# A change to a kernel

A Trainium2 kernel in raw Bass. Each change is traced through the code before it is run; then its result is given, and at the end why.

## The inputs

From the reference program:

~~~python
kernel_name = 'mk_xattn_ffn_d1_seqx_r2_26bdc1'
~~~

The reference program's inputs, by name, type and shape:

~~~text
x: float32 [8, 224, 512]
ctx_1024: float32 [8, 750, 512]
L0_xattn_wq: float32 [512, 512]
L0_xattn_bq: float32 [512]
L0_xattn_wk: float32 [512, 512]
L0_xattn_bk: float32 [512]
L0_xattn_wv: float32 [512, 512]
L0_xattn_bv: float32 [512]
L0_xattn_wo: float32 [512, 512]
L0_xattn_bo: float32 [512]
L0_ffn_w_gate: float32 [1408, 512]
L0_ffn_w_up: float32 [1408, 512]
L0_ffn_w_down: float32 [512, 1408]
~~~

## The kernel

This version passes the check below. Parts that the changes do not touch are left out, as marked.

~~~python
from contextlib import ExitStack
import concourse.bass as bass
from concourse import mybir
F32 = mybir.dt.float32
F32R = mybir.dt.float32r
ALU = mybir.AluOpType
ACT = mybir.ActivationFunctionType
AX = mybir.AxisListType
P = 128
B, SQ, D = 8, 224, 512
SK = 750
H = 16
DK = D // H
KC = D // P
HG = P // DK
G = H // HG
UNITS = B * G
STACK = 3 * DK + 2
# ... lines 19 to 29 left out
SLICES = ((0, 512), (512, 512), (1024, 384))
W_ITEMS = 3 * FC
# ... lines 32 to 44 left out
def wait(eng, sem, value):
    if not isinstance(value, int) or value > 0:
        eng.wait_ge(sem, value)
def load_recips(sp, recip_s, att_r, rows, r_in):
    by_place = recip_s.rearrange("(c j) q -> j c q", j=HG)
# ... lines 50 to 53 left out
def scale_att(nc, pool, s, t):
# ... lines 55 to 59 left out
    nc.gpsimd.tensor_tensor(s.att_r[:, :, :], s.att_r[:, :, :], s.bv[:, :, None].to_broadcast((P, KC, P)),
                            ALU.add).then_inc(s.att_scaled, 1)
class Shared:
    def __init__(self, nc, ctx):
        def sb(name, shape, dt=F32):
            return ctx.enter_context(nc.sbuf_tensor(name, shape, dt))
        def sem(name):
            return ctx.enter_context(nc.semaphore(name))
        self.identity, self.wt = sb("identity", [P, P]), sb("wt", [P, W_BATCH, 512])
        self.xb, self.bo, self.x2, self.y = [self.wt[:, n, :] for n in range(4)]
# ... lines 70 to 72 left out
        ctx_buf, ks_buf = sb("ctx_buf", [P, 2 * KC * SK], F32R), sb("ks_buf", [P, G // 2 * HG * SK], F32R)
        self.ctx_hi, self.ctx_lo = [ctx_buf[:, n * KC * SK:(n + 1) * KC * SK].rearrange(
# ... lines 75 to 80 left out
        self.early_kstack = ks_buf[0:STACK, :].rearrange("p (g h s) -> p g h s", g=G // 2, h=HG)
        self.kept_hi = ks_buf[:, 0:KEPT_ITEMS * D].rearrange("p (n c q) -> p n c q", c=KC, q=P)
        self.att_lo = sb("att_lo", [P, KC, P], F32R)
        self.att_r, self.bv = sb("att_r", [P, KC, P]), sb("bv_sb", [P, KC])
# ... lines 85 to 93 left out
        self.o_done, self.x2_ready, self.x2_stored = sem("o_done"), sem("x2_ready"), sem("x2_stored")
        self.stats_ready, self.var_ready = sem("stats_ready2"), sem("var_ready2")
# ... lines 96 to 101 stand in the diff
        if end <= 8:
            return self.kept_hi[:, first:end]
# ... lines 104 to 108 left out
def load_att(sp, s, att_s, recip_s, rows):
    sp.dma_start(s.att_lo[:, :, :].bitcast(F32), att_s[:, bass.ds(rows, P)].rearrange(
        "(c p) q -> p c q", p=P)).then_inc(s.att_in, 16)
    load_recips(sp, recip_s, s.att_r, rows, s.r_in)
def add_bias(nc, pool, s, t):
    pool.wait_ge(s.x_in, t * 16 + 16)
    nc.gpsimd.tensor_tensor(s.xb[:, :], s.xb[:, :], s.bo[:, :], ALU.add).then_inc(s.xb_ready, 1)
# ... lines 116 to 118 left out
def attention_lo(nc, dve, s, t):
    dve.wait_ge(s.att_hi_ready, t + 1)
    nc.vector.tensor_tensor(s.att_lo[:, :, :], s.att_r[:, :, :], s.att_hi[:, :, :].bitcast(F32),
                            ALU.subtract).then_inc(s.att_lo_ready, 1)
# ... lines 123 to 133 left out
def normalise(nc, dve, s, t):
# ... lines 135 to 137 left out
    nc.vector.tensor_scalar(s.y[:, :], s.x2[:, :], s.mv[:, 0:1], s.rstd[:, :], ALU.subtract, ALU.mult
# ... lines 139 to 144 left out
def turned_lo(nc, dve, s, group, bank, hi, lo):
    dve.wait_ge(s.T_hi_ready, group + 1)
    n = lo.shape[1]
    nc.vector.tensor_tensor(lo, bank[:, 0:n * P].rearrange("p (c q) -> p c q", c=n), hi.bitcast(F32),
                            ALU.subtract).then_inc(s.T_lo_ready, 1)
def weights_lo(nc, dve, s, k, hi, lo):
    dve.wait_ge(s.w_hi_ready, k + 1)
    nc.vector.tensor_tensor(lo, lo.bitcast(F32), hi.bitcast(F32), ALU.subtract).then_inc(s.w_lo_ready, 1)
# ... lines 153 to 161 left out
class Quantiser:
    def __init__(self, nc, sb, sem, tag, width, slots, bmax=None):
# ... lines 164 to 201 left out
    def codes(self, dve, n, mag, width, c0=0):
# ... lines 203 to 207 left out
        self.nc.vector.scalar_tensor_tensor(out=code, in0=mag, scalar=FLOOR, in1=code, op0=ALU.max,
                                            op1=ALU.subtract).then_inc(self.code_ready, 1)
# ... lines 210 to 215 left out
def make_identity(pool, identity, ready, before=0):
    pool.memset(identity[:, :], 0.0).then_inc(ready, 1)
# ... lines 218 to 226 stand in the diff
        def sem(name):
# ... lines 228 to 233 stand in the diff
        bq_sb = sb("bq_sb", [P, G])
        xt, xn = sb("xt", [QT, X_SLOTS, 2, D]), [sb("xn", [QT, 2, D]), wt[0:QT, 2:4, :]]
# ... lines 236 to 240 left out
        t_banks = [ctx.enter_context(nc.psum_tensor(f"t_bank0{i}", [P, 512], F32)) for i in range(2)]
        q_banks = [ctx.enter_context(nc.psum_tensor(f"q_bank{i}", [P, 512], F32)) for i in range(4)]
        w_bank = ctx.enter_context(nc.psum_tensor("w_bank", [P, 512], F32))
# ... lines 244 to 249 left out
        x_loaded = [sem(f"x_loaded{i}") for i in range(X_SLOTS)]
        stats_ready, std_ready, rstd_ready, xn_ready = (
# ... lines 252 to 260 stand in the diff
                          ).then_inc(q_stored[b % 2], 16)
        @block.sync
        def _(sp):
# ... lines 264 to 266 left out
                sp.dma_start(xt[:, b % X_SLOTS], xv[b]).then_inc(x_loaded[b % X_SLOTS], 16)
            load_x(0)
# ... lines 269 to 274 stand in the diff
                sp.dma_start(wraw_kv[:, k - 1], w.rearrange("(c p) n -> p c n", p=P)).then_inc(w_loaded[k], 16)
                load_x(k + 2)
            sp.dma_start(item[:, :], w_items[0]).then_inc(item_loaded, 16)
            sp.dma_start(ctx_raw[:, :, :], ctxT[0].rearrange("(c p) s -> p c s", p=P)
                         ).then_inc(first_ctx_loaded, 16)
            for b in range(B):
                if 5 <= b + X_SLOTS < B:
                    load_x(b + X_SLOTS)
                if b == B - 1:
                    sp.wait_ge(item_copied, 1)
                    sp.dma_start(w_s[0], w_T[:, :, :]).then_inc(item_stored, 16)
# ... lines 286 to 290 left out
        @block.gpsimd
        def _(pool):
            pool.memset(eps[:, :], EPS).then_inc(eps_ready, 1)
            pool.wait_ge(eps_ready, 1)
            make_identity(pool, identity, identity_ready)
            pool.wait_ge(identity_ready, 2)
            for g in range(G // 2):
                for h in range(HG):
                    wait(pool, stack_ready, g * HG + h)
                    pool.memset(early_kstack[96:STACK, g, h, :].bitcast(F32), 1.0).then_inc(stack_ready, 1)
            pool.wait_ge(stack_ready, G // 2 * HG)
            def weights_lo(n):
# ... lines 303 to 309 stand in the diff
            for n in range(KC + 2, 2 * KC):
                weights_lo(n)
            quant.values(pool, 0, 0, item[:, :], 512)
            for c in range(2, KC):
                pool.wait_ge(ctx_hi_ready, c + 1)
                nc.gpsimd.tensor_tensor(ctx_lo[:, c, :], ctx_raw[:, c, :], ctx_hi[:, c, :].bitcast(F32),
                                        ALU.subtract).then_inc(ctx_lo_ready, 1)
        @block.scalar
        def _(act):
# ... lines 319 to 328 left out
            def weights_hi(b):
                for n in (2 * b, 2 * b + 1):
                    k, c = divmod(n, KC)
                    act.wait_ge(w_loaded[k + 1], 16)
                    nc.scalar.activation((wk_hi, wv_hi)[k][:, c, :], wraw_kv[:, k, c], ACT.Copy
# ... lines 334 to 343 left out
            for b in range(B):
# ... lines 345 to 348 left out
                if b == B - 1:
                    act.wait_ge(item_T, 1)
                    nc.scalar.activation(w_T[:, :, :], w_bank[:, :].rearrange("p (c q) -> p c q", c=KC), ACT.Copy
                                         ).then_inc(item_copied, 1)
                for g in range(G):
                    act.wait_ge(q_done, G * b + g + 1)
                    if g == 0:
                        wait(act, q_stored[b % 2], 32 * (b // 2))
# ... lines 357 to 365 left out
                if b == B - 2:
                    act.wait_ge(first_ctx_loaded, 16)
                    for c in range(KC):
                        nc.scalar.activation(ctx_hi[:, c, :], ctx_raw[:, c, :], ACT.Copy
                                             ).then_inc(ctx_hi_ready, 1)
        @block.vector
        def _(dve):
            def norm(b):
# ... lines 374 to 385 left out
                for t in range(2):
                    nc.vector.tensor_scalar(xn[b % 2][:, t, :], xt[:, s, t, :], mv[:, t, 0:1],
                                            rstd[:, t:t + 1], ALU.subtract, ALU.mult
                                            ).then_inc(xn_ready, 1)
            def x_lo(b):
                for t in range(2):
                    dve.wait_ge(xT_hi_ready, 2 * b + t + 1)
                    s = slice(t * QT, (t + 1) * QT)
                    nc.vector.tensor_tensor(
                        xT_lo[:, b % 2, :, s],
                        t_banks[t][:, 0:KC * QT].rearrange("p (c q) -> p c q", c=KC),
                        xT_hi[:, b % 2, :, s].bitcast(F32), ALU.subtract).then_inc(xT_lo_ready, 1)
            norm(0)
            for c in range(KC):
                dve.wait_ge(wq_hi_ready, c + 1)
                nc.vector.tensor_tensor(wq_lo[:, c], wraw_q[:, c], wq_hi[:, c].bitcast(F32),
                                        ALU.subtract).then_inc(wq_lo_ready, 1)
# ... lines 403 to 405 left out
            for b in range(B):
# ... lines 407 to 410 left out
                if b == B - 1:
                    for c in range(2):
                        dve.wait_ge(ctx_hi_ready, c + 1)
                        nc.vector.tensor_tensor(ctx_lo[:, c, :], ctx_raw[:, c, :],
                                                ctx_hi[:, c, :].bitcast(F32), ALU.subtract
                                                ).then_inc(ctx_lo_dve, 1)
                for g in range(G):
                    dve.wait_ge(q_hi_ready, G * b + g + 1)
                    nc.vector.scalar_tensor_tensor(
                        out=qst_lo[:, b % 2, g, :], in0=q_banks[g][:, 0:SQ], scalar=bq_sb[:, g:g + 1],
                        in1=qst_hi[:, b % 2, g, :].bitcast(F32), op0=ALU.add, op1=ALU.subtract
                    ).then_inc(q_lo_ready, 1)
                if b == 2:
                    dve.wait_ge(item_loaded, 16)
# ... lines 425 to 427 left out
        @block.tensor
        def _(pe):
            def turn_x(b):
                for t in range(2):
                    pe.wait_ge(xn_ready, 2 * b + t + 1)
                    wait(pe, xT_lo_ready, 2 * b + t - 1)
                    for c in range(KC):
                        last = nc.tensor.transpose(t_banks[t][:, c * QT:(c + 1) * QT],
                                                   xn[b % 2][:, t, c * P:(c + 1) * P],
                                                   identity[0:QT, 0:QT])
# ... lines 438 to 440 left out
            for b in range(B):
                if 1 < b + 1 < B:
                    turn_x(b + 1)
                if b == B - 1:
                    pe.wait_ge(quant.value_ready, 1)
                    for c in range(KC):
                        last = nc.tensor.transpose(w_bank[:, c * P:(c + 1) * P], item[:, c * P:(c + 1) * P],
                                                   identity[:, :])
                    last.then_inc(item_T, 1)
# ... lines 450 to 465 left out
def unit_plan(g, last):
# ... lines 467 to 490 left out
    for op in main[:end]:
        plan.append(op)
        if op[0] in ("max", "scores"):
# ... lines 494 to 496 left out
                plan += [fill for n, fill in enumerate(fills) if slot == LAST_SLOTS[g][n]]
            else:
# ... lines 499 to 506 stand in the diff
        def sem(name):
            return ctx.enter_context(nc.semaphore(name))
        ctx_hi, ctx_lo, early_kstack = s.ctx_hi, s.ctx_lo, s.early_kstack
# ... lines 510 to 516 stand in the diff
        ones = sb("ones", [CH, DK])
        warm = sb("warm", [CH, 1])
        mx = sb("mx", [QT, 2 * HG])
# ... lines 520 to 523 left out
        max_banks = ctx.enter_context(nc.psum_tensor("max_banks", [P, 2, 2, 512], F32))
        score_banks = [ctx.enter_context(nc.psum_tensor(f"score_bank{i}", [P, 512], F32))
                       for i in range(2)]
# ... lines 527 to 533 stand in the diff
        k_stacked = [sem(f"k_stacked{i}") for i in range(G)]
        first_k_stacked = [sem(f"first_k_stacked{j}") for j in range(HG)]
        q_stacked = [sem(f"q_stacked{i}") for i in range(G)]
        m_stacked = [sem(f"m_stacked{i}") for i in range(G)]
        tile_done, max_ready = sem("tile_done"), sem("max_ready")
# ... lines 539 to 545 stand in the diff
        items_loaded, wT_ready = sem("items_loaded"), sem("wT_ready")
        wT_stored = [sem("wT_stored0"), sem("wT_stored1")]
        HALF = NCH // 2
# ... lines 549 to 554 left out
        def kstack(g):
            return (early_kstack, late_kstack)[g // 2][:, g % 2]
# ... lines 557 to 572 left out
        def ctx_lo_count(b, c):
            return b * 2 + (c - 1)
        def batches(fori, batch):
            batch(0, False)
# ... lines 577 to 583 stand in the diff
                    eng.dma_start(kstack(g)[r * DK:(r + 1) * DK, j, :].bitcast(F32),
                                  part[j * DK:(j + 1) * DK, g % 2, :].bitcast(F32)
                                  ).then_inc(by_head[j] if by_head else k_stacked[g], 16)
# ... lines 587 to 593 stand in the diff
                        "b (j i) q -> i (b j) q", i=DK)
                    sp.dma_start(qstack[r * DK:(r + 1) * DK, g, :, :].bitcast(F32), src
                                 ).then_inc(q_stacked[g], 16)
            def stack_m(g):
                for r, row in enumerate((row_hi, row_lo)):
                    dst = qstack[96 + r:97 + r, g, :, :].rearrange("o h (t q) -> o (h t) q", t=2)
                    sp.dma_start(dst.bitcast(F32), row[:, :].bitcast(F32)).then_inc(m_stacked[g], 16)
            def load_items(b):
                sp.dma_start(wt[:, :, :], w_items[bass.ds(b * W_BATCH + 1, W_BATCH)].rearrange(
                    "n p c -> p n c")).then_inc(items_loaded, 16)
            def load_early():
                sp.wait_ge(ctx_lo_ready, ctx_lo_count(B - 1, KC - 1))
                sp.dma_start(s.wo_raw, woT.rearrange("(c p) n -> p c n", p=P)).then_inc(s.wo_loaded, 16)
                sp.dma_start(s.bv[:, :], bv).then_inc(s.bv_loaded, 16)
                for k in range(2):
                    sp.wait_ge(att_stored[k], 64 * (B - 1))
                sp.dma_start(s.att_lo[:, :, :].bitcast(F32), att_s[:, 0:P].rearrange(
                    "(c p) q -> p c q", p=P)).then_inc(s.att_in, 16)
                sp.dma_start(recips[:, :], sums_s[:, 0:EARLY_SUMS].rearrange(
                    "h (s q) -> h s q", s=HEAD_ROWS)).then_inc(sums_in, 16)
            def store_recips():
                sp.wait_ge(recips_ready, 1)
                sp.dma_start(recip_s[:, 0:EARLY_SUMS].rearrange(
                    "h (s q) -> h s q", s=HEAD_ROWS), recips[:, :]).then_inc(recips_stored, 16)
            def load_late(g):
                if g == 0:
                    sp.wait_ge(recips_stored, 16)
                    load_recips(sp, recip_s, s.att_r, 0, s.r_in)
                elif g == 1:
                    sp.dma_start(s.xb[:, :], x[0:P, :]).then_inc(s.x_in, 16)
                    sp.dma_start(s.bo[:, :], bo[None, :].to_broadcast((P, D))).then_inc(s.bo_loaded, 16)
                    sp.wait_ge(v_ready, NCH * B)
                    for k in range(EARLY_GROUPS):
                        first, end = W_GROUPS[k]
                        sp.dma_start(s.early_items(first, end).bitcast(F32),
                                     w_s[first:end].rearrange("n p c q -> p n c q")
                                     ).then_inc(s.w_loaded[k], 16)
                elif g == 2:
                    sp.wait_ge(s.o_done, 1)
                    load_att(sp, s, att_s, recip_s, P)
                    sp.wait_ge(s.x2_ready, 1)
                    sp.dma_start(x2_s[0:P, :], s.x2[:, :]).then_inc(s.x2_stored, 16)
                    sp.dma_start(s.xb[:, :], x[P:2 * P, :]).then_inc(s.x_in, 16)
            def store_att(bb, g, ready):
                sp.wait_ge(att_ready, ready)
                sp.dma_start(att_s[g * P:(g + 1) * P, bass.ds(bb, SQ)], att[:, g % 2, 0:SQ]
                             ).then_inc(att_stored[g % 2], 16)
                sp.dma_start(sums_s[g * HG:(g + 1) * HG, bass.ds(bb, SQ)], att[0:P:DK, g % 2, SQ:2 * SQ]
                             ).then_inc(att_stored[g % 2], 16)
            sp.wait_ge(item_stored, 16)
            load_items(0)
            sp.wait_ge(q_stored[0], 32 * (B // 2))
            sp.wait_ge(q_stored[1], 32 * (B // 2 - 1) + 16 * 4)
# ... lines 647 to 657 left out
            def batch(b, last):
                snap = (lambda v: v) if isinstance(b, int) else sp.snap
# ... lines 660 to 665 left out
                if not last:
                    sp.wait_ge(ctx_lo_ready, snap(ctx_lo_count(b, KC - 1)))
                    if isinstance(b, int) and b == 0:
                        sp.wait_ge(ctx_lo_dve, 2)
                    sp.dma_start(ctx_raw[:, :, :], ctx_v[bass.ds(next_b, 1)].rearrange(
# ... lines 671 to 708 left out
        def _(pool):
            pool.memset(ones[:, :], 1.0).then_inc(const_ready, 1)
            pool.wait_ge(const_ready, 1)
            def split_ctx(b):
                pool.wait_ge(ctx_lo_dve, b * 2 + 2)
                for c in range(2, KC):
                    pool.wait_ge(ctx_hi_ready, b * KC + (c + 1))
                    nc.gpsimd.tensor_tensor(ctx_lo[:, c, :], ctx_raw[:, c, :],
                                            ctx_hi[:, c, :].bitcast(F32), ALU.subtract
                                            ).then_inc(ctx_lo_ready, 1)
# ... lines 719 to 732 left out
            pool.wait_ge(q_stored[0], 32 * (B // 2))
            pool.wait_ge(q_stored[1], 32 * (B // 2 - 1) + 16 * 4)
            for g in range(G // 2):
                for h in range(HG):
                    wait(pool, ones_ready, g * HG + h)
                    pool.memset(late_kstack[96:STACK, g, h, :].bitcast(F32), 1.0).then_inc(ones_ready, 1)
            pool.wait_ge(ones_ready, G // 2 * HG)
            def batch(b, last):
                quant.ratios(pool, b * W_BATCH, 0, wt[:, 0, :], 512)
                wait(pool, pv_done, b * G)
# ... lines 743 to 749 left out
                for g in range(1, G):
# ... lines 751 to 759 left out
                    pool.wait_ge(pv_done, b * G + g)
# ... lines 761 to 767 left out
        def _(act):
            def split_ctx(b):
                wait(act, ctx_loaded, b * 16)
                for c in range(KC):
                    nc.scalar.activation(ctx_hi[:, c, :], ctx_raw[:, c, :], ACT.Copy
                                         ).then_inc(ctx_hi_ready, 1)
            def k_hi(g, bank, hh):
                k0, keys = K_HALVES[hh]
                nc.scalar.activation(kT_hi[:, g % 2, k0:k0 + keys], side_banks[bank][:, 0:keys],
                                     ACT.Identity, bias=bk_sb[:, g:g + 1]).then_inc(k_hi_ready, 1)
            def take_products(before, g, b_stored, bank):
                act.wait_ge(pv_done, before + 1)
                wait(act, att_stored[g % 2], b_stored * 64 + 32 * (g // 2))
                nc.scalar.activation(att[:, g % 2, :], side_banks[bank][:, 0:2 * SQ], ACT.Copy
                                     ).then_inc(att_ready, 1)
# ... lines 783 to 795 left out
            act.wait_ge(bk_loaded, 16)
# ... lines 797 to 871 left out
        def _(dve):
            def split_ctx(b):
                for c in range(2):
                    dve.wait_ge(ctx_hi_ready, b * KC + (c + 1))
                    nc.vector.tensor_tensor(ctx_lo[:, c, :], ctx_raw[:, c, :],
                                            ctx_hi[:, c, :].bitcast(F32), ALU.subtract
                                            ).then_inc(ctx_lo_dve, 1)
# ... lines 879 to 884 left out
            def last_sums(part):
# ... lines 886 to 888 left out
                if part == 0:
                    dve.wait_ge(pv_done, UNITS - 1)
# ... lines 891 to 896 left out
            def output_weights_lo(c):
                dve.wait_ge(wo_hi_ready, c + 1)
                nc.vector.tensor_tensor(s.wo_lo[:, c, :], s.wo_raw[:, c, :], s.wo_hi[:, c, :].bitcast(F32),
                                        ALU.subtract).then_inc(wo_lo_ready, 1)
# ... lines 901 to 906 left out
            def row_rest(V):
                dve.wait_ge(row_hi_ready, V + 1)
                nc.vector.scalar_tensor_tensor(out=row_lo[:, :], in0=max_turned, scalar=-1.0,
                                               in1=row_hi[:, :].bitcast(F32), op0=ALU.mult,
                                               op1=ALU.subtract).then_inc(mrow_ready, 1)
            def k_lo(g, bank, hh, count):
                dve.wait_ge(k_hi_ready, count)
                k0, keys = K_HALVES[hh]
                nc.vector.scalar_tensor_tensor(out=kT_lo[:, g % 2, k0:k0 + keys],
# ... lines 916 to 918 left out
                                               op0=ALU.add, op1=ALU.subtract).then_inc(k_split, 1)
            dve.wait_ge(bk_loaded, 16)
# ... lines 921 to 931 left out
            def batch(b, last):
                for g in range(G):
                    plan, pieces = plans[g, last]
                    if g == 0:
                        dve.wait_ge(items_loaded, b * 16 + 16)
                        quant.scales(dve, b * W_BATCH, 0, wt[:, 0, :], 512)
                    for op, *at in plan:
# ... lines 939 to 965 left out
                        elif op == "scores" and g == 0 and at[1] == 1:
                            h = at[0]
                            quant.codes(dve, b * W_BATCH + h, wt[:, h, :], 512)
                            if h + 1 < W_BATCH:
                                quant.scales(dve, b * W_BATCH + (h + 1), (h + 1) % 2, wt[:, h + 1, :], 512)
# ... lines 971 to 986 left out
        @block.tensor
        def _(pe):
            def max_scores(V, g, h, t):
                wait(pe, max_ready, V * (2 * HG) + (2 * h + t - 1))
                for s, k0 in enumerate((0, SK - KH)):
                    last = nc.tensor.matmul(max_banks[0:QT, t, s, 0:KH],
                                            qstack[0:96, g, h, t * QT:(t + 1) * QT],
# ... lines 994 to 1003 left out
            def scores(b, g, h, cp):
                wait(pe, probs_ready, b * (G * PAIRS) + (PAIRS * g + HALF * h + cp - 1))
                for k in range(2):
                    c = 2 * cp + k
                    last = nc.tensor.matmul(score_banks[(HALF * h + cp) % 2][0:CH, k * SQ:(k + 1) * SQ],
                                            kstack(g)[0:STACK, h, c * CH:(c + 1) * CH],
                                            qstack[0:STACK, g, h, :],
# ... lines 1011 to 1021 stand in the diff
                    (wk_hi[:, c, g * P:(g + 1) * P], wk_lo[:, c, g * P:(g + 1) * P],
                     ctx_hi[:, c, k0:k0 + keys], ctx_lo[:, c, k0:k0 + keys])],
                    start=c == 0, stop=c == KC - 1)
            def project_v(n, bank, c):
                s = slice(n * CH, (n + 1) * CH)
                return split_products(nc, side_banks[bank][0:CH, :], [
                    (ctx_hi[:, c, s], ctx_lo[:, c, s], wv_hi[:, c, :], wv_lo[:, c, :])],
                    start=c == 0, stop=c == KC - 1)
            def turn_maxima(V):
                pe.wait_ge(max_ready, V * (2 * HG) + 2 * HG)
                wait(pe, mrow_ready, V)
                nc.tensor.transpose(max_turned, mx[:, :], identity[0:QT, 0:QT]
                                    ).then_inc(mT_done, 1)
            def first_keys(V, hh, c):
                if c == 0:
                    wait(pe, k_split, 2 * V + hh - 1)
                if V == 0 and hh == 0:
                    context_ready(0, c)
# ... lines 1040 to 1045 stand in the diff
                        first_keys(V, hh, c)
            pe.wait_ge(q_stacked[0], 16 * Q_DMAS)
# ... lines 1048 to 1052 left out
            pe.wait_ge(const_ready, 1)
# ... lines 1054 to 1056 left out
            def batch(b, last):
                for g in range(G):
# ... lines 1059 to 1061 left out
                    left[before] = (att_ready, b * G + g)
# ... lines 1063 to 1067 left out
                    for op, *at in plan:
                        if op == "max":
                            max_scores(b * G + (g + 1), (g + 1) % G, *at)
                        elif op == "scores":
# ... lines 1072 to 1074 left out
                            if isinstance(b, int) and b == 0 and g == 2 and h == 0 and cp == 0:
                                pe.wait_ge(ones_ready, G // 2 * HG)
                            scores(b, g, h, cp)
                        elif op == "fill":
# ... lines 1079 to 1101 left out
                            elif kind == "Y":
                                pe.wait_ge(quant.value_ready, Y_ITEM + 1)
                                for c in range(KC):
                                    last_mm = nc.tensor.transpose(
                                        side_banks[bank][:, c * P:(c + 1) * P],
                                        s.y[:, c * P:(c + 1) * P], identity[:, :])
                                last_mm.then_inc(s.T_done, 1)
                                continue
                            else:
                                pe.wait_ge(quant.value_ready, b * W_BATCH + (k + 1))
                                for c in range(KC):
                                    last_mm = nc.tensor.transpose(
                                        side_banks[bank][:, c * P:(c + 1) * P],
                                        wt[:, k, c * P:(c + 1) * P], identity[:, :])
# ... lines 1116 to 1152 left out
                    last_mm.then_inc(pv_done, 1)
                    if has_early(g, last):
# ... lines 1155 to 1161 stand in the diff
        def sem(name):
            return ctx.enter_context(nc.semaphore(name))
        late_hi = sb("late_hi", [P, W_ITEMS - KEPT_ITEMS, KC, P], F32R)
        late_lo = sb("late_lo", [P, W_ITEMS - EARLY_ITEMS, KC, P], F32R)
        identity, w_loaded = s.identity, s.w_loaded
# ... lines 1167 to 1177 left out
        gu_banks = ctx.enter_context(nc.psum_tensor("gu_banks", [P, 2, 2, 512], F32))
        o_bank = ctx.enter_context(nc.psum_tensor("o_bank", [P, 512], F32))
        t_banks = [ctx.enter_context(nc.psum_tensor(f"t_bank{i}", [P, 512], F32)) for i in range(2)]
        d_bank = ctx.enter_context(nc.psum_tensor("d_bank", [P, 512], F32))
# ... lines 1182 to 1198 left out
        def number(i):
            return isinstance(i, int)
        def has_o(i):
            return not number(i) or i + 2 < NT
        def has_gu(i):
            return not number(i) or 0 <= i + 1 < NT
        def has_d(i):
            return not number(i) or i >= 0
        def has_next(i):
            return not number(i) or i + 3 < NT
        def h_item(i):
            return i * 2 + (1 if not number(i) or i < NT - 1 else 0)
# ... lines 1211 to 1217 left out
        def h_group(i, n):
            return i * 4 + (n + (2 if not number(i) or i < NT - 1 else 1))
        def y_group(i):
            return i * 4 + 5 if has_d(i) else i + 2
        def h_bank(i, n):
            return h_group(i, n) % 2 if number(i) else n % 2
        def y_bank(i):
            return y_group(i) % 2 if number(i) else 1
        def steps(fori, step, last_steps):
# ... lines 1227 to 1229 left out
                for par in range(2):
                    step(k * 2 + par, par)
# ... lines 1232 to 1238 stand in the diff
                first, end = W_GROUPS[k]
                sp.dma_start(lo_items(first, end).bitcast(F32),
                             w_s[first:end].rearrange("n p c q -> p n c q")
# ... lines 1242 to 1244 left out
            for k in range(2):
                sp.wait_ge(s.att_stored[k], 32 * UNITS // 2)
            sp.dma_start(last_recips[:, :], sums_s[:, EARLY_SUMS:].rearrange(
                "h (s q) -> h s q", s=HEAD_ROWS)).then_inc(last_sums_in, 16)
            def step(i, par):
                snap = (lambda v: v) if number(i) else sp.snap
# ... lines 1251 to 1253 left out
                if not number(i) or i > 0:
                    sp.wait_ge(out_ready, outs)
                    sp.dma_start(out[bass.ds(before_row, P), :], x2r[:, :]).then_inc(out_stored, 16)
                if has_next(i):
                    sp.wait_ge(o_done, tiles)
                    load_att(sp, s, att_s, recip_s, next_row)
                if has_o(i) and not (number(i) and i + 2 == LAST):
                    sp.wait_ge(x2_ready, tiles)
                    sp.dma_start(x2_s[bass.ds(x2_row, P), :], x2[:, :]).then_inc(x2_stored, 16)
                if has_next(i):
                    sp.dma_start(xb[:, :], x[bass.ds(next_row, P), :]).then_inc(x_in, 16)
                if has_d(i):
                    sp.wait_ge(x2_stored, x2_rows_stored)
                    wait(sp, out_stored, out_bytes)
                    sp.dma_start(x2r[:, :], x2_s[bass.ds(row, P), :]).then_inc(x2_in, 16)
                if number(i) and i == -1:
                    for k in range(GU_GROUPS, len(W_GROUPS)):
                        load_weights(k)
                if number(i) and i == 0:
                    sp.wait_ge(last_recips_ready, 1)
                    sp.dma_start(recip_s[:, EARLY_SUMS:].rearrange("h (s q) -> h s q", s=HEAD_ROWS),
                                 last_recips[:, :]).then_inc(last_recips_stored, 16)
                if number(i) and i == 1:
# ... lines 1277 to 1286 left out
        @block.gpsimd
# ... lines 1288 to 1311 left out
        @block.scalar
        def _(act):
# ... lines 1314 to 1331 left out
            def step(i, par):
                if number(i) and i == 0:
# ... lines 1334 to 1339 left out
                if number(i) and i == -1:
# ... lines 1341 to 1343 left out
                if number(i) and i == 0:
# ... lines 1345 to 1349 left out
                if number(i) and i == -1:
                    attention_hi(nc, act, s, i + 3)
                if number(i) and i == 0:
# ... lines 1353 to 1362 left out
                if has_next(i) and (not number(i) or i > -1):
# ... lines 1364 to 1381 left out
        @block.vector
        def _(dve):
# ... lines 1384 to 1400 left out
                                        ).then_inc(out_ready, 1)
            def split_weights(groups):
# ... lines 1403 to 1408 stand in the diff
                    quant.scales(dve, h_item(i), 0, hbuf[:, par, :], FF)
                if number(i) and i == 0:
                    split_weights(range(GU_GROUPS, GU_GROUPS + 2))
                if not number(i) or 0 < i:
# ... lines 1413 to 1415 left out
                if has_o(i):
                    if not number(i) or i > -1:
# ... lines 1418 to 1421 left out
                if number(i) and i == -1:
# ... lines 1423 to 1425 left out
                if number(i) and i == 0:
# ... lines 1427 to 1431 left out
                if number(i) and i == -1:
                    attention_lo(nc, dve, s, i + 3)
                if number(i) and i == 0:
# ... lines 1435 to 1444 left out
                if has_next(i) and (not number(i) or i > -1):
                    attention_lo(nc, dve, s, i + 3)
                if number(i) and i == -1:
# ... lines 1448 to 1480 left out
        @block.tensor
        def _(pe):
# ... lines 1483 to 1487 left out
            def turn(group, bank, item, src, width):
                pe.wait_ge(quant.value_ready, item + 1)
                wait(pe, T_lo_ready, group - 1)
                for c in range(width // P):
                    last = nc.tensor.transpose(t_banks[bank][:, c * P:(c + 1) * P],
                                               src[:, c * P:(c + 1) * P], identity[:, :])
                last.then_inc(T_done, 1)
            def turn_h(i, par, n):
                c0, width = SLICES[n]
                item = h_item(i) + (n if number(i) and i == LAST else 0)
                turn(h_group(i, n), h_bank(i, n), item, hbuf[:, par, c0:c0 + width], width)
            def gate_up(i, n):
                c0, width = SLICES[n]
                wait(pe, h_ready, i * 3 + (n + 2))
                for part, done in ((0, gate_done), (1, up_done)):
                    if number(i) and i == -1:
# ... lines 1504 to 1509 left out
            def down(i, n, bank):
                pe.wait_ge(T_lo_ready, h_group(i, n) + 1)
                c0, width = SLICES[n]
                return split_products(nc, columns(bank[:, :]), [
# ... lines 1514 to 1519 stand in the diff
                    for c in range(KC):
                        last = split_products(nc, o_bank[:, :], [
# ... lines 1522 to 1537 left out
                if has_d(i):
                    wait(pe, out_ready, i)
                    if number(i) and i == 0:
# ... lines 1541 to 1564 left out
def bass_cross_attention_ffn(nc, x, ctxT, wqT, bq, wkT, bk, wvT, bv, woT, bo, w_items, out):
    with ExitStack() as ctx:
        q_s = nc.dram_tensor("q_s", [2, B, D, SQ], F32, kind="Internal").ap()
        att_s = nc.dram_tensor("att_s", [D, B * SQ], F32, kind="Internal").ap()
        sums_s = nc.dram_tensor("sums_s", [H, B * SQ], F32, kind="Internal").ap()
        recip_s = nc.dram_tensor("recip_s", [H, B * SQ], F32, kind="Internal").ap()
        w_s = nc.dram_tensor("w_s", [W_ITEMS, P, KC, P], F32, kind="Internal").ap()
        x2_s = nc.dram_tensor("x2_s", [B * SQ, D], F32, kind="Internal").ap()
        s = Shared(nc, ctx)
# ... lines 1574 to 1592 stand in the diff
    from concourse.bass_utils import run_bass_kernel_spmd
    nc = bacc.Bacc("TRN2", target_bir_lowering=False, num_devices=1)
    given = {n: np.asarray(a) for n, a in inputs.items()}
# ... lines 1596 to 1598 left out
    w_items = np.concatenate([w[c0 // P:(c0 + width) // P] for c0, width in SLICES for w in w_gu]
                             + [w_down])
    laid = {
        "x": given["x"].reshape(B * SQ, D),
        "ctxT": given["ctx_1024"].transpose(0, 2, 1),
        "wqT": given["L0_xattn_wq"].T, "bq": given["L0_xattn_bq"].reshape(G, P).T,
        "wkT": given["L0_xattn_wk"].T, "bk": given["L0_xattn_bk"].reshape(G, P).T,
        "wvT": given["L0_xattn_wv"].T, "bv": given["L0_xattn_bv"].reshape(G, P).T,
        "woT": given["L0_xattn_wo"].T, "bo": given["L0_xattn_bo"],
        "w_items": w_items,
# ... lines 1609 to 1617 left out
~~~

## The check

Each version is built for the chip and then run in the instruction-level simulator with its race detector on. The run must end, and the outputs must be finite and agree with the reference within bounds. A version can fail by a data race, a semaphore race, a deadlock, NaN or inf, wrong values, a read of memory that it has not written, or a refusal by the build. The simulator fills memory that was never written with NaN and refuses most reads of bytes that still belong to an earlier tile.

## Change 1, to the kernel above

~~~diff
--- before.py
+++ after.py
@@ -96,6 +96,8 @@
         self.std_ready, self.rstd_ready, self.y_ready = sem("std_ready2"), sem("rstd_ready2"), sem("y_ready")
         self.T_done, self.T_hi_ready, self.T_lo_ready = sem("T_done"), sem("T_hi_ready"), sem("T_lo_ready")
         self.att_stored = [sem("att_stored0"), sem("att_stored1")]
+        self.bk, self.bk_loaded = sb("bk_sb", [P, G]), sem("bk_loaded")
+        self.att_ready, self.pv_done = sem("att_ready"), sem("pv_done")
     def early_items(self, first, end):
         return self.kept_lo[:, first:end] if end <= 8 else self.early_w[:, first:end]
     def hi_items(self, late_hi, first, end):
@@ -218,9 +220,9 @@
     pool.wait_ge(ready, before + 1)
     pool.affine_select(out=identity[:, :], in_=identity[:, :], compare_op=ALU.not_equal, fill=1.0,
                        base=0, pattern=[[-1, P]], channel_multiplier=1).then_inc(ready, 1)
-def prepare(nc, x, wqT, bq, wkT, wvT, w_items, wk_hi, wk_lo, wv_hi, wv_lo, q_s, w_s, early_kstack,
+def prepare(nc, s, block, x, wqT, bq, wkT, wvT, w_items, wk_hi, wk_lo, wv_hi, wv_lo, q_s, w_s, early_kstack,
             ctxT, ctx_raw, ctx_hi, ctx_lo, ctx_hi_ready, ctx_lo_ready, ctx_lo_dve, q_stored, item_stored,
-            identity, wt):
+            item_copied, bk, wkv_lo_ready):
     with ExitStack() as ctx:
         def sb(name, shape, dt=F32):
             return ctx.enter_context(nc.sbuf_tensor(name, shape, dt))
@@ -228,6 +230,7 @@
             return ctx.enter_context(nc.semaphore(name))
         X_SLOTS = 3
         qst_hi, qst_lo = sb("qst_hi", [P, 2, G, SQ], F32R), sb("qst_lo", [P, 2, G, SQ], F32R)
+        identity, wt = s.identity, s.wt
         item, w_T = wt[:, 0, :], wt[:, 1, :].rearrange("p (c q) -> p c q", c=KC)
         wraw_kv, wraw_q = sb("wraw_kv", [P, 2, KC, D]), sb("wraw_q", [P, KC, D])
         wq_hi, wq_lo = sb("wq_hi", [P, KC, D], F32R), sb("wq_lo", [P, KC, D], F32R)
@@ -252,9 +255,8 @@
             sem("stats_ready"), sem("std_ready"), sem("rstd_ready"), sem("xn_ready"))
         xT_done, xT_hi_ready, xT_lo_ready = sem("xT_done"), sem("xT_hi_ready"), sem("xT_lo_ready")
         q_done, q_hi_ready, q_lo_ready = sem("q_done"), sem("q_hi_ready"), sem("q_lo_ready")
-        item_loaded, item_T, item_copied = sem("item_loaded0"), sem("item_T0"), sem("item_copied0")
+        item_loaded, item_T = sem("item_loaded0"), sem("item_T0")
         first_ctx_loaded = sem("first_ctx_loaded")
-        block = ctx.enter_context(nc.Block())
         def store_q(eng, b, part, first, end):
             eng.dma_start(q_s[part, b, first * P:end * P].rearrange("(g p) q -> p g q", p=P),
                           (qst_hi, qst_lo)[part][:, b % 2, first:end].bitcast(F32)
@@ -269,6 +271,7 @@
             for c in range(KC):
                 sp.dma_start(wraw_q[:, c], wqT[c * P:(c + 1) * P, :]).then_inc(wq_loaded[c], 16)
             sp.dma_start(bq_sb[:, :], bq).then_inc(bq_loaded, 16)
+            sp.dma_start(s.bk[:, :], bk).then_inc(s.bk_loaded, 16)
             load_x(1)
             load_x(2)
             for k, w in ((1, wkT), (2, wvT)):
@@ -303,7 +306,8 @@
                 k, c = divmod(n, KC)
                 pool.wait_ge(w_hi_ready, n + 1)
                 nc.gpsimd.tensor_tensor((wk_lo, wv_lo)[k][:, c, :], wraw_kv[:, k, c],
-                                        (wk_hi, wv_hi)[k][:, c, :].bitcast(F32), ALU.subtract)
+                                        (wk_hi, wv_hi)[k][:, c, :].bitcast(F32), ALU.subtract
+                                        ).then_inc(wkv_lo_ready, 1)
             for n in range(KC + 2):
                 weights_lo(n)
             quant.ratios(pool, 0, 0, item[:, :], 512)
@@ -499,8 +503,8 @@
                 plan += fills[slot * len(fills) // slots:(slot + 1) * len(fills) // slots]
             slot += 1
     return plan + main[end + 1 if next_unit else end:], pieces
-def attend(nc, s, x, ctxT, bk, q_s, w_items, w_s, att_s, wk_hi, wk_lo, wv_hi, wv_lo, qstack, ctx_raw,
-           ctx_hi_ready, ctx_lo_ready, ctx_lo_dve, q_stored, item_stored, woT, bv, bo, x2_s, sums_s, recip_s):
+def attend(nc, s, block, x, ctxT, q_s, w_items, w_s, att_s, wk_hi, wk_lo, wv_hi, wv_lo, qstack, ctx_raw,
+           wkv_lo_ready, ctx_hi_ready, ctx_lo_ready, ctx_lo_dve, q_stored, item_stored, item_copied, woT, bv, bo, x2_s, sums_s, recip_s):
     with ExitStack() as ctx:
         def sb(name, shape, dt=F32):
             return ctx.enter_context(nc.sbuf_tensor(name, shape, dt))
@@ -510,7 +514,6 @@
         identity, wt, att, att_stored = s.identity, s.wt, s.att, s.att_stored
         late_kstack = sb("late_kstack", [STACK, G // 2, HG, SK], F32R)
         kT_hi, kT_lo = sb("kT_hi", [P, 2, SK], F32R), sb("kT_lo", [P, 2, SK], F32R)
-        bk_sb = sb("bk_sb", [P, G])
         v_sb = sb("v_sb", [CH, NCH, D])
         probs = sb("probs", [CH, HG, NCH * SQ])
         half_sum = sb("half_sum", [CH, HG, 3 * SQ])
@@ -527,7 +530,7 @@
         max_turned = max_banks[0:2 * HG, 1, 1, KH:KH + QT]
         side_banks = [ctx.enter_context(nc.psum_tensor(f"side_bank{i}", [P, 512], F32))
                       for i in range(2)]
-        const_ready, bk_loaded = sem("const_ready"), sem("bk_loaded")
+        const_ready, bk_sb, bk_loaded = sem("const_ready"), s.bk, s.bk_loaded
         ctx_loaded, ones_ready = sem("ctx_loaded"), sem("ones_ready")
         piece_done, k_hi_ready, k_split, v_ready = (sem("piece_done"), sem("k_hi_ready"),
                                                     sem("k_split"), sem("v_ready"))
@@ -539,7 +542,7 @@
         mT_done, row_hi_ready, mrow_ready = sem("mT_done"), sem("row_hi_ready"), sem("mrow_ready")
         scores_done, probs_ready, sums_ready = sem("scores_done"), sem("probs_ready"), sem("sums_ready")
         pool_added = sem("pool_added")
-        pv_done, att_ready = sem("pv_done"), sem("att_ready")
+        pv_done, att_ready = s.pv_done, s.att_ready
         sums_in, recips_ready, recips_stored = sem("sums_in"), sem("recips_ready"), sem("recips_stored")
         wo_hi_ready, wo_lo_ready = sem("wo_hi_ready"), sem("wo_lo_ready")
         last_added, last_sum_ready = sem("last_added"), sem("last_sum_ready")
@@ -577,7 +580,6 @@
             with fori(1, B - 1) as b:
                 batch(b, False)
             batch(B - 1, True)
-        block = ctx.enter_context(nc.Block())
         def stack_k(eng, g, heads=range(HG), by_head=None):
             for j in heads:
                 for r, part in enumerate((kT_hi, kT_hi, kT_lo)):
@@ -587,7 +589,6 @@
         @block.sync
         def _(sp):
             ctx_v = ctxT.rearrange("b (c p) s -> b p c s", p=P)
-            sp.dma_start(bk_sb[:, :], bk).then_inc(bk_loaded, 16)
             def load_q(b, g):
                 for r, hl in enumerate((0, 1, 0)):
                     src = q_s[hl, bass.ds(b, 1), g * P:(g + 1) * P, :].rearrange(
@@ -1011,11 +1012,10 @@
                                             start=True, stop=True)
                 last.then_inc(scores_done, 1)
             def context_ready(b, c):
-                if not isinstance(b, int) or b > 0:
-                    if c < 2:
-                        pe.wait_ge(ctx_lo_dve, b * 2 + (c + 1))
-                    else:
-                        pe.wait_ge(ctx_lo_ready, ctx_lo_count(b, c))
+                if c < 2:
+                    pe.wait_ge(ctx_lo_dve, b * 2 + (c + 1))
+                else:
+                    pe.wait_ge(ctx_lo_ready, ctx_lo_count(b, c))
             def project_k(g, bank, hh, c):
                 k0, keys = K_HALVES[hh]
                 return split_products(nc, side_banks[bank][:, 0:keys], [
@@ -1040,6 +1040,8 @@
                 mm = project_k(V, hh, hh, c)
                 if c == KC - 1:
                     mm.then_inc(piece_done, 1)
+            pe.wait_ge(wkv_lo_ready, 2 * KC)
+            pe.wait_ge(item_copied, 1)
             for V in range(AHEAD - 1):
                 for hh in range(2):
                     for c in range(KC):
@@ -1155,7 +1157,7 @@
                         for n in range(EARLY_FIRST, EARLY):
                             early(n)
             batches(pe.Fori, batch)
-def feed_forward(nc, s, x, att_s, w_s, x2_s, out, sums_s, recip_s):
+def feed_forward(nc, s, block, x, att_s, w_s, x2_s, out, sums_s, recip_s):
     with ExitStack() as ctx:
         def sb(name, shape, dt=F32):
             return ctx.enter_context(nc.sbuf_tensor(name, shape, dt))
@@ -1232,7 +1234,6 @@
             for i in range(NT - 4, LAST - 1):
                 step(i, i % 2)
             last_steps(LAST - 1, (LAST - 1) % 2)
-        block = ctx.enter_context(nc.Block())
         @block.sync
         def _(sp):
             def load_weights(k):
@@ -1403,6 +1404,7 @@
                 for k in groups:
                     weights_lo(nc, dve, s, k, hi_items(*W_GROUPS[k]), lo_items(*W_GROUPS[k]))
             split_weights(range(2, EARLY_GROUPS))
+            dve.wait_ge(s.pv_done, UNITS)
             def step(i, par):
                 if has_d(i):
                     dve.wait_ge(h_ready, i * 3 + 3)
@@ -1514,6 +1516,8 @@
                     (hT_hi[:, c, :], hT_lo[:, c, :], down_hi[:, c], down_lo[:, c])
                     for c in range(c0 // P, (c0 + width) // P)], start=n == 0, stop=n == len(SLICES) - 1)
             def step(i, par):
+                if number(i) and i == -1:
+                    pe.wait_ge(s.att_ready, UNITS)
                 if has_o(i) and (not number(i) or i > -1):
                     pe.wait_ge(x2_ready, i + 2)
                     pe.wait_ge(att_lo_ready, i + 3)
@@ -1574,19 +1578,21 @@
         wk_hi, wk_lo, wv_hi, wv_lo = [
             s.early_w[:, n * KC:(n + 1) * KC].rearrange("p k c q -> p k (c q)") for n in range(4)]
         ctx_raw = s.raw_buf[:, :].rearrange("p (c s) -> p c s", c=KC)
-        with ExitStack() as kept:
-            ctx_hi_ready, ctx_lo_ready, ctx_lo_dve, q_stored0, q_stored1, item_stored = [
-                kept.enter_context(nc.semaphore(name))
-                for name in ("ctx_hi_ready", "ctx_lo_ready", "ctx_lo_dve", "q_stored0", "q_stored1",
-                             "item_stored0")]
-            qstack = kept.enter_context(nc.sbuf_tensor("qstack", [STACK, G, HG, SQ], F32R))
-            prepare(nc, x, wqT, bq, wkT, wvT, w_items, wk_hi, wk_lo, wv_hi, wv_lo, q_s, w_s, s.early_kstack,
-                    ctxT, ctx_raw, s.ctx_hi, s.ctx_lo, ctx_hi_ready, ctx_lo_ready, ctx_lo_dve,
-                    (q_stored0, q_stored1), item_stored, s.identity, s.wt)
-            attend(nc, s, x, ctxT, bk, q_s, w_items, w_s, att_s, wk_hi, wk_lo, wv_hi, wv_lo, qstack, ctx_raw,
-                   ctx_hi_ready, ctx_lo_ready, ctx_lo_dve, (q_stored0, q_stored1), item_stored, woT, bv, bo,
-                   x2_s, sums_s, recip_s)
-        feed_forward(nc, s, x, att_s, w_s, x2_s, out, sums_s, recip_s)
+        kept = ctx.enter_context(ExitStack())
+        ctx_hi_ready, ctx_lo_ready, ctx_lo_dve, q_stored0, q_stored1, item_stored, item_copied, wkv_lo_ready = [
+            kept.enter_context(nc.semaphore(name))
+            for name in ("ctx_hi_ready", "ctx_lo_ready", "ctx_lo_dve", "q_stored0", "q_stored1",
+                         "item_stored0", "item_copied0", "wkv_lo_ready")]
+        qstack = kept.enter_context(nc.sbuf_tensor("qstack", [STACK, G, HG, SQ], F32R))
+        with nc.Block() as block:
+            prepare(nc, s, block, x, wqT, bq, wkT, wvT, w_items, wk_hi, wk_lo, wv_hi, wv_lo, q_s, w_s,
+                    s.early_kstack, ctxT, ctx_raw, s.ctx_hi, s.ctx_lo, ctx_hi_ready, ctx_lo_ready, ctx_lo_dve,
+                    (q_stored0, q_stored1), item_stored, item_copied, bk, wkv_lo_ready)
+            attend(nc, s, block, x, ctxT, q_s, w_items, w_s, att_s, wk_hi, wk_lo, wv_hi, wv_lo, qstack, ctx_raw,
+                   wkv_lo_ready, ctx_hi_ready, ctx_lo_ready, ctx_lo_dve, (q_stored0, q_stored1), item_stored,
+                   item_copied, woT, bv, bo, x2_s, sums_s, recip_s)
+            kept.close()
+            feed_forward(nc, s, block, x, att_s, w_s, x2_s, out, sums_s, recip_s)
 def kernel(**inputs):
     import numpy as np
     import concourse.bacc as bacc
~~~

### Trace

1. Hunks in order.
- Shared: gains `bk`, `bk_loaded`, `att_ready` and `pv_done`.
- `prepare` signature: takes `s` and `block`. `item_copied` and `wkv_lo_ready` come from outside, and its own Block is gone.
- Prepare SP: loads `s.bk`.
- Prepare Pool: `weights_lo` now increments `wkv_lo_ready`.
- `attend`: signature, no own `bk_sb`, Block or bias load. `pv_done` and `att_ready` come from Shared.
- `context_ready`: now also waits for b = 0.
- Attend PE: before the first keys, waits `wkv_lo_ready` >= 8 and `item_copied` >= 1.
- `feed_forward`: no Block. DVE waits `pv_done` >= 64 after the first split; PE waits `att_ready` >= 64 in step -1.
- Top level: one Block around all three, `kept` closed before `feed_forward`.

2. Boundary one, PSUM. Prepare allocates t 0-1, q 2-5 and w 6. Attend allocates max 0-3, score 4-5 and side 6-7. Can `side_banks[0]` be written while Act still reads `w_bank`? Act's copy carries `.then_inc(item_copied, 1)`, and PE executes `pe.wait_ge(item_copied, 1)` before `for V in range(AHEAD - 1)`. Bank 7 had no user. Bank 6 is ordered.

3. Banks 0-5. The first maximum matmul follows `pe.wait_ge(q_stacked[0], 16 * Q_DMAS)`. Those DMAs sit on SP behind `q_stored[0]` >= 128 and `q_stored[1]` >= 96 + 64 = 160. The stores move `qst_hi` and `qst_lo`, whose producers read the q banks. The t banks are read by `x_lo`, before the projections that use `xT_lo`. Act and DVE are done with all six banks.

4. First products, b = 0. `context_ready(0,c)` gives `ctx_lo_dve` 1 and 2, then `ctx_lo_count` = 1 and 2. Prepare produces exactly two increments on each from c = 0,1 on DVE and c = 2,3 on Pool, so the waits can be met. `wkv_lo_ready`: n runs 0..5, then 6..7, which is 8 = 2 * KC increments. Pool's subtraction waits `w_hi_ready`, so the hi halves are covered too.

5. Ones rows of `early_kstack`. `scores` reads rows 0:98, and rows 96-97 come from Pool memsets in prepare, formerly behind the barrier. Pool executes `pool.wait_ge(stack_ready, G // 2 * HG)` before its first `weights_lo`, so PE's wait for 8 covers the memsets. The late half has `ones_ready`.

6. SBUF reuse, offsets from the end of `qstack`, with DK = 32, HG = 4, G = 4. Prepare: qst 0-14336, `wraw_kv` to 30720, `wraw_q` to 38912, wq hi and lo to 55296, `bq_sb`, xt to about 67600, xn to about 71696, then lines left out. Attend: `late_kstack` 24000, kT to about 36000. With CH = 125 and NCH = 6 (750 keys), `v_sb` runs to about 48288, probs to about 69792, `half_sum` to about 80544, and `ones` is 128 bytes there.

7. Does `late_kstack` overwrite a q store in flight? Pool waits both `q_stored` semaphores before its memsets, and SP has the same waits. Pool's own reads of `wraw_kv` carried `wkv_lo_ready`; PE waits on it before the first product, and Act's kT writes follow PE. v, probs and half_sum follow PE work issued after every q projection; the Trainium skill states that matmuls complete in program order, so wq is no longer read.

8. `pool.memset(ones[:, :], 1.0)` comes first in attend's Pool body, with no new wait. Pool last waited `ctx_hi_ready` = 4, which Act increments in b = 6 after `q_done` reached 28. PE may still project b = 7. `ones` lies at about 80544-80672. If `xT_hi` and `xT_lo` (7168 each) follow xn, `xT_lo` starts near 78864 and its slot 0 ends near 82448. Batch 7 uses slot 1; slot 0 belongs to batch 6, finished by then. The order of lines 236 to 240 is left out, so this rests on a likely layout. It is the least certain point of the first boundary.

9. `wt`. `load_items(0)` follows `sp.wait_ge(item_stored, 16)`. That store follows `item_copied`, which follows `item_T`, issued on PE after `turn_x(7)`. So xn slot 1 in `wt[:, 2:4]`, item and `w_T` have all been read. DVE touches the items only after its own batch 7.

10. Bias. `s.bk` is written by one DMA with +16; both readers keep `wait_ge(bk_loaded, 16)`. Prepare and `feed_forward` grow by 16 bytes plus padding, while attend's copy goes away.

11. Boundary two, SBUF. `late_hi` and `late_lo` cover qstack, kT, v and probs. Act's last `take_products` waits for the last `pv_done`, and Act's feed work comes behind it. SP's `store_att` waits `att_ready`; its last call is in left-out lines, but must be among SP's final work to reach `32 * UNITS // 2` = 1024 per semaphore. A weight load behind it follows the last PV.

12. DVE first runs `split_weights(range(2, EARLY_GROUPS))` before its new wait. It writes early buffers loaded after `v_ready` = NCH * B and waits `w_hi_ready` from Act. Everything later waits `pv_done` = 64: one increment per unit, 8 * 4 = 64. That can be met.

13. Boundary two, PSUM: gu 0-3, o 4, t 5-6, d 7. PE waits `att_ready` >= 64 in step -1. Act's last reading of the side bank carries that increment, and score banks were consumed before the last PV. Act does not depend on feed PE work for it, so no cycle. Pool's feed body is left out and gets no new wait; its printed helpers wait on DMA or peers.

14. Semaphores freed inside the open Block: attend counts from zero in both versions, so numbers are either not reused or reset; the Trainium skill does not say how release works. The cross-phase ones are now in Shared or `kept`. The nesting is still last in, first out.

15. Weighing. The forecast is a pass. The riskiest new accesses are Pool's early memset of `ones` over prepare's operands, held by the `ctx_hi_ready` wait plus the slot parity, and side bank 0, closed by `pe.wait_ge(item_copied, 1)`. The remaining doubt is a race in left-out feed Pool lines, or a semaphore reused without a barrier.

Verdict before the run: it passes the check (chance of passing: 69 in 100).

### Result

The version passed the check. It also gave the right result on a Trainium2 chip.

## Why change 1 passed

A near version failed with a data race:

~~~text
RaceCondition: Single-core race (core 0)
READ(ctx_buf) without proper synchronization with prior op WRITE(ctx_buf) which is DVE instruction #111, but this READ is only synchronized with DVE instructions through #110.
Prior Instruction I-525 : DVE TensorTensor wait:S[ctx_hi_ready]>=1 out=[dt.float32r@ctx_buf_set+3000:[[6000, 128], [1, 750]]] in=[dt.float32@raw_buf_set:[[3000, 128], [1, 750]], dt.float32@ctx_buf_set:[[6000, 128], [1, 750]]] op=AluOpType.subtract  update:S[ctx_lo_dve]++1
[cut]
~~~

From that version to this one:

~~~diff
--- before.py
+++ after.py
@@ -1013,9 +1013,8 @@
                 last.then_inc(scores_done, 1)
             def context_ready(b, c):
-                if not isinstance(b, int) or b > 0:
-                    if c < 2:
-                        pe.wait_ge(ctx_lo_dve, b * 2 + (c + 1))
-                    else:
-                        pe.wait_ge(ctx_lo_ready, ctx_lo_count(b, c))
+                if c < 2:
+                    pe.wait_ge(ctx_lo_dve, b * 2 + (c + 1))
+                else:
+                    pe.wait_ge(ctx_lo_ready, ctx_lo_count(b, c))
             def project_k(g, bank, hh, c):
                 k0, keys = K_HALVES[hh]
~~~

The version puts `prepare`, `attend` and `feed_forward` in one Block, so no Block end separates the last writes of `prepare` from the first reads of `attend`. The easiest place to break is the first key projection: PE reads `ctx_hi` and `ctx_lo` of batch 0, which `prepare` fills late, at `b == B - 2` on Act and `b == B - 1` on DVE, with the rest on Pool.

The guard is `context_ready(0, c)`, now without its `b > 0` condition: `pe.wait_ge(ctx_lo_dve, b * 2 + (c + 1))` asks for 1 and 2, and `ctx_lo_count` asks for 1 and 2 on `ctx_lo_ready`. `prepare` gives exactly two increments on each.

The near version kept the condition, so PE skipped all four waits. Its message names the DVE subtract I-525, writing `ctx_buf` at offset 3000 (KC * SK = 3000, so `ctx_lo` chunk 0) and updating `ctx_lo_dve`, and a READ synchronized only through DVE #110, not #111. The printed part does not name the reader; likely it is PE's product in `project_k`.

The rule, a read of bytes that another engine writes must be synchronized with that write, comes from the message; the Trainium skill's architecture overview agrees that engines run in parallel and meet only at semaphores. The other crossings rest on waits such as those on `wkv_lo_ready`, `item_copied`, `q_stored`, `item_stored`, `pv_done` and `att_ready`.

The trace in hindsight. The forecast was right. Step 4 decided it: it counted the batch 0 waits against two increments per semaphore, which is the point the near version misses. It showed that the waits can be met and said less about the race their absence causes. Step 15 ranked `ones` and side bank 0 above it.

Steps 1, 11, 12 and 13 give a wrong count. `UNITS = B * G` is 8 * 4 = 32, not 64, so DVE waits `pv_done` >= 32, PE waits `att_ready` >= 32, and `32 * UNITS // 2` is 512 per semaphore, not 1024. The argument survives, since there is one increment per unit and the waits ask for `UNITS`. The other recounted values agree: 128 and 160, 8 and 28.

Step 6 took CH = 125 and NCH = 6 from 750 keys, step 8 guessed the order of the unprinted tensors, step 11 guessed the place of the last `store_att` and the extent of `late_hi`, and step 14 guessed how released semaphores behave. The pass settles that the simulator found no race there; it does not confirm the guessed layout or that rule.

To carry over. When Blocks are merged into one, look in the later phase for waits skipped on the first trip, such as `b > 0`, because the Block end stood in for them; then count that the earlier phase's increments meet the restored waits.
